# A change to a kernel

A Trainium2 kernel in raw Bass. Each change is traced through the code before it is run; then its result is given, and at the end why.

## The inputs

The reference program's inputs, by name, type and shape:

~~~text
x: float32 [16, 64, 256]
ctx_512: float32 [16, 64, 64]
L0_xattn_Wq: float32 [2048, 256]
L0_xattn_w_kc_q: float32 [16, 128, 192]
L0_xattn_w_kc_kv: float32 [16, 128, 64]
L0_xattn_W_qr: float32 [16, 192, 64]
L0_xattn_W_kr: float32 [16, 64, 64]
L0_xattn_Wo: float32 [256, 2048]
L0_ffn_router_w: float32 [16, 256]
L0_ffn_expert_bias: float32 [16]
L0_ffn_gate_proj: float32 [16, 256, 224]
L0_ffn_up_proj: float32 [16, 256, 224]
L0_ffn_down_proj: float32 [16, 224, 256]
~~~

## The kernel

This version passes the check below. Parts that the changes do not touch are left out, as marked.

~~~python
from contextlib import ExitStack
import numpy as np
# ... lines 3 to 8 stand in the diff
AX = mybir.AxisListType
P = 128
B, S, D = 16, 64, 256
L, DC = 64, 64
H, K, CQ, R = 16, 128, 192, 64
E, F, TOPK = 16, 224, 4
T = B * S // P
IC = D // P
# ... lines 17 to 24 stand in the diff
        def sem(name):
            return es.enter_context(nc.semaphore(name))
        X = sb("X", [P, T, D])
# ... lines 28 to 41 stand in the diff
        KCB = WORK[0:CQ - P, H * K:].rearrange("p (h k) -> p h k", h=H)
        STAGE = sb("STAGE", [P, 2 * H * D])
        WQ = STAGE[:, 0:H * D].rearrange("p (h i) -> p h i", h=H)
        WO = STAGE[:, H * D:].rearrange("p (h i) -> p h i", h=H)
        WD = STAGE[0:FH, :].rearrange("p (e c i) -> p e c i", e=E, c=2)
        KCKV = sb("KCKV", [P, H, DC])
# ... lines 48 to 56 stand in the diff
        MX = sb("MX", [P, 2, NP])
        SM = sb("SM", [P, 2, NP])
        RI = sb("RI", [P, 2, NP])
# ... lines 60 to 62 left out
        RSTD = sb("RSTD", [P, T])
        ST62 = sb("ST62", [P, 6])
        MV2 = sb("MV2", [P, 2])
# ... lines 66 to 78 stand in the diff
        I4F = sb("I4F", [P, TOPK])
        D4 = sb("D4", [P, TOPK])
# ... lines 81 to 89 stand in the diff
        ACT_T = CA[0:FH, :, :].rearrange("p h d -> p (h d)")[:, 0:4 * P].rearrange("p (b c n) -> p b c n", b=2, c=2)
        bank = [es.enter_context(nc.psum_tensor(f"bank{i}", [P, 512], F32)) for i in range(8)]
        ld = {n: sem(f"ld_{n}") for n in ("x", "kv", "const", "qr", "kc0", "kc1", "wq0", "wq1", "kckv", "wo0", "wo1",
                                          "router", "wgu", "wd")}
        absorb_done = sem("absorb_done")
        setup = sem("setup")
        ln_stats, ln_aggr, ln_eps, ln_rstd, ln_done = (sem(n) for n in ("ln_stats", "ln_aggr", "ln_eps", "ln_rstd", "ln_done"))
        ropa, ropb, ropc = sem("rope_cos"), sem("rope_sin"), sem("rope_done")
        xt_done, xt_evac = sem("xt_done"), sem("xt_evac")
        kvt_done, kvt_evac = sem("kvt_done"), sem("kvt_evac")
        c_done, c_evac = sem("c_done"), sem("c_evac")
        ek_done, ek_evac = sem("ek_done"), sem("ek_evac")
        m_done, m_evac = sem("m_done"), sem("m_evac")
        n_done, n_evac = sem("n_done"), sem("n_evac")
        g_done, g_evac_a, g_evac_v = sem("g_done"), sem("g_evac_act"), sem("g_evac_dve")
        s_done, max_done, sub_done, exp_done = sem("s_done"), sem("max_done"), sem("sub_done"), sem("exp_done")
        sum_done, rcp_done, norm_done = sem("sum_done"), sem("rcp_done"), sem("norm_done")
        pt_done, pt_evac = sem("pt_done"), sem("pt_evac")
        bd_ready = sem("bd_ready")
# ... lines 109 to 128 stand in the diff
                h = slice(8 * g, 8 * g + 8)
                sp.dma_start(KCA[:, h, :], kcqT_a[:, h, :]).then_inc(ld[f"kc{g}"], 16)
                sp.dma_start(KCB[:, h, :], kcqT_b[:, h, :]).then_inc(ld[f"kc{g}"], 16)
            for g in range(2):
                sp.dma_start(WQ[:, 8 * g:8 * g + 8, :], wq[:, 8 * g:8 * g + 8, :]).then_inc(ld[f"wq{g}"], 16)
            sp.dma_start(KCKV[:, :, :], kckv).then_inc(ld["kckv"], 16)
            for g in range(2):
# ... lines 136 to 156 stand in the diff
                gp.tensor_tensor(KT1[:, :, lo:lo + hd], KVD[:, :, src:src + hd],
                                 RS[:, lo:lo + hd].unsqueeze(1).to_broadcast([P, B, hd]), ALU.mult).then_inc(ropa, 1)
            gp.tensor_tensor(KR[:, :, :], KVD[:, :, :], RC[:, :].unsqueeze(1).to_broadcast([P, B, DC]),
                             ALU.mult).then_inc(ropa, 1)
            gp.wait_ge(ropa, 3)
            gp.tensor_tensor(KR[:, :, :], KR[:, :, :], KT1[:, :, :], ALU.add).then_inc(ropc, 1)
            gp.wait_ge(setup, 2)
# ... lines 164 to 169 stand in the diff
                gp.tensor_tensor(BD[:, :, :].rearrange("p b (c d) -> p b c d", c=2),
# ... lines 171 to 179 stand in the diff
            tile(0, first=True)
# ... lines 181 to 189 stand in the diff
                return act.activation(dst, src, ACT.Copy)
            for q in range(4):
                act.wait_ge(xt_done, q + 1)
                evac(XNT[:, :, 2 * q * P:(2 * q + 2) * P],
                     bank[q][:, :].rearrange("p (c n) -> p c n", c=IC)).then_inc(xt_evac, 1)
            for q in range(2):
                act.wait_ge(kvt_done, q + 1)
                evac(KVT[:, 8 * q:8 * q + 8, :],
                     bank[4 + q][:, :].rearrange("p (b l) -> p b l", b=8)).then_inc(kvt_evac, 1)
            for g in range(2):
                h = slice(8 * g, 8 * g + 8)
                act.wait_ge(c_done, g + 1)
                evac(CA[:, h, :], bank[g][:, :].rearrange("p (h d) -> p h d", h=8)).then_inc(c_evac, 1)
                evac(CB[:, h, :], bank[2 + g][0:CQ - P, :].rearrange("p (h d) -> p h d", h=8)).then_inc(c_evac, 1)
            for g in range(2):
                act.wait_ge(ek_done, g + 1)
                evac(EK[:, 8 * g:8 * g + 8, :],
                     bank[4 + g][:, :].rearrange("p (h d) -> p h d", h=8)).then_inc(ek_evac, 1)
            for g in range(4):
                act.wait_ge(m_done, g + 1)
                evac(M[:, :, 4 * g:4 * g + 4, :],
                     bank[6 + g % 2][:, :].rearrange("p (c h d) -> p c h d", c=IC, h=4)).then_inc(m_evac, 1)
# ... lines 212 to 218 stand in the diff
                    act.wait_ge(s_done, 2 * t)
                evac(GD[0:64, 4 * g:4 * g + 4, :, 0:64],
                     bank[g][0:64, :].rearrange("p (q b s) -> p q b s", q=4, b=2)).then_inc(g_evac_a, 1)
            def exp(t, b):
                act.wait_ge(sub_done, 2 * t + b + 1)
                act.activation(PR[:, b, :, :], PR[:, b, :, :], ACT.Exp).then_inc(exp_done, 1)
            def pt(t, b, first=False):
                act.wait_ge(pt_done, 2 * t + b + 1)
                if not first:
                    act.wait_ge(ctx_done, 2 * t + b - 1)
                evac(PT[:, b, :], bank[2 + b][:, :]).then_inc(pt_evac, 1)
# ... lines 230 to 236 stand in the diff
                act.wait_ge(rt, 6 * t + 2)
                act.activation(D4[:, :], D4[:, :], ACT.Exp, accum_out=S4[:, :]).then_inc(top_exp, 1)
            def tile(t, first=False, second=False, last=False):
                exp(t, 0)
                exp(t, 1)
                pt(t, 0, first)
                if not last:
                    g_half(t + 1, 0)
                pt(t, 1, first)
                if not last:
                    g_half(t + 1, 1)
                if not first:
                    xt2(t - 1, second)
                    top(t - 1)
# ... lines 251 to 253 left out
            tile(1, second=True)
            with act.Fori(2, T - 1) as t:
                tile(t)
# ... lines 257 to 279 stand in the diff
            for t in range(T):
                dve.bn_stats(ST6[:, t, :], X[:, t, :]).then_inc(ln_stats, 1)
# ... lines 282 to 285 left out
            dve.tensor_scalar(VE[:, :], MV[:, :, 1], EPS, None, ALU.add).then_inc(ln_eps, 1)
            dve.wait_ge(ln_rstd, 1)
# ... lines 288 to 294 stand in the diff
                    dve.wait_ge(s_done, 2 * t)
                dve.tensor_copy(GD[64:128, 4 * g:4 * g + 4, :, 64:128],
                                bank[g][64:128, :].rearrange("p (q b s) -> p q b s", q=4, b=2)).then_inc(g_evac_v, 1)
            def scores(t, b, first=False):
# ... lines 299 to 301 left out
                dve.tensor_reduce(MX[:, b, :], sc, AX.X, ALU.max).then_inc(max_done, 1)
# ... lines 303 to 305 left out
                dve.tensor_tensor(PR[:, b, :, :], sc, MX[:, b, :].unsqueeze(2).to_broadcast([P, NP, L]),
                                  ALU.subtract).then_inc(sub_done, 1)
            def norm(t, b):
                u = 2 * t + b
                dve.wait_ge(exp_done, u + 1)
                dve.tensor_reduce(SM[:, b, :], PR[:, b, :, :], AX.X, ALU.add).then_inc(sum_done, 1)
# ... lines 312 to 314 left out
                dve.tensor_tensor(PR[:, b, :, :], PR[:, b, :, :], RI[:, b, :].unsqueeze(2).to_broadcast([P, NP, L]),
                                  ALU.mult).then_inc(norm_done, 1)
            def latent(t, b, first=False):
                dve.wait_ge(ctx_done, 2 * t + b + 1)
                if not first:
                    dve.wait_ge(out_done, t)
# ... lines 321 to 327 stand in the diff
                xt = X[:, bass.ds(t, 1), :].rearrange("p a i -> p (a i)")
                dve.tensor_tensor(xt, bank[5][:, 0:D], xt, ALU.add).then_inc(x1_done, 1)
                wait_alone(x1_done, t + 1)
# ... lines 331 to 334 left out
                dve.tensor_scalar(VE2[:, :], MV2[:, 1:2], EPS, None, ALU.add).then_inc(l2_eps, 1)
            def norm2(t, first=False):
# ... lines 337 to 348 stand in the diff
                dve.tensor_scalar(D4[:, :], M8[:, 0:TOPK], M8[:, 0:1], None, ALU.subtract).then_inc(rt, 1)
                dve.max_index(I8[:, :], M8[:, :], LG[:, :]).then_inc(rt, 1)
# ... lines 351 to 370 stand in the diff
                    residual(t - 1)
                norm(t, 0)
                norm(t, 1)
                if not first:
                    norm2(t - 1, second)
# ... lines 376 to 423 stand in the diff
            for g in range(2):
                pe.wait_ge(xt_evac, 4)
# ... lines 426 to 429 left out
                last.then_inc(c_done, 1)
# ... lines 431 to 488 left out
                last.then_inc(s_done, 1)
            def transposed(t, b):
# ... lines 491 to 497 stand in the diff
                pe.wait_ge(bd_ready, t + 1)
                if not first or b:
                    pe.wait_ge(ctx_evac, 2 * t + b)
                pe.matmul(bank[4][:, :], BD[:, b, :], PT[:, b, :], start=True, stop=True).then_inc(ctx_done, 1)
# ... lines 502 to 527 stand in the diff
                    project(t - 1, second)
                transposed(t, 0)
                if not last:
                    queries(t + 1, 0)
                attend(t, 0, first)
                transposed(t, 1)
                if not first:
                    route(t - 1, second)
                if not last:
# ... lines 537 to 591 stand in the diff
    from concourse.bass_utils import run_bass_kernel_spmd
    a = {k: np.asarray(v) for k, v in inputs.items()}
# ... lines 594 to 597 left out
    inv = (np.float32(1.0) / np.float32(10000.0) ** (np.arange(0, DC, 2, dtype=np.float32) / np.float32(DC))).astype(np.float32)
    ang = np.arange(L, dtype=np.float32)[:, None] * inv[None, :]
# ... lines 600 to 611 stand in the diff
        "kcqT_b": w("w_kc_q").transpose(2, 0, 1)[P:],
        "wq": w("Wq").reshape(H, K, D).transpose(1, 0, 2),
        "kckv": w("w_kc_kv").transpose(1, 0, 2),
        "woT": w("Wo").reshape(D, H, K).transpose(2, 1, 0),
        "rwT": f("router_w").reshape(E, IC, P).transpose(2, 1, 0),
# ... lines 617 to 630 stand in the diff
~~~

## The check

Each version is built for the chip and then run in the instruction-level simulator with its race detector on. The run must end, and the outputs must be finite and agree with the reference within bounds. A version can fail by a data race, a semaphore race, a deadlock, NaN or inf, wrong values, a read of memory that it has not written, or a refusal by the build. The simulator fills memory that was never written with NaN and refuses most reads of bytes that still belong to an earlier tile.

## Change 1, to the kernel above

~~~diff
--- before.py
+++ after.py
@@ -3,6 +3,8 @@
 import concourse.bass as bass
 from concourse import mybir
 F32 = mybir.dt.float32
+F16 = mybir.dt.float16
+I32 = mybir.dt.int32
 U32 = mybir.dt.uint32
 ALU = mybir.AluOpType
 ACT = mybir.ActivationFunctionType
@@ -17,8 +19,14 @@
 FH = F // 2
 NP = H // 2
 EPS = 1e-5
-def build(nc, x, ctxd, rope_c, rope_s, wqrT, wkrT, kcqT_a, kcqT_b, wq, kckv, woT,
-          rwT, bias, wgu, wd, ident, half, iota, out):
+XR = D + E
+NT = (B * S * TOPK - E) // P + E
+UN = 4
+NG = -(-NT // UN)
+NOWHERE = 8192
+C_IDN, C_ROPE_C, C_ROPE_S, C_HALF, C_IOTA, C_STEP, C_BELOW, C_G, C_TRI, C_END = (
+    int(v) for v in np.cumsum([0, P, DC, DC, 2, P, T, E * E, 1, P]))
+def build(nc, x, ctxd, const, wqrT, wkrT, kcqT_a, kcqT_b, wq, kckv, woT, rwT, bias, wgu, wd, out):
     with ExitStack() as es:
         def sb(name, shape, dt=F32):
             return es.enter_context(nc.sbuf_tensor(name, shape, dt))
@@ -28,14 +36,20 @@
         XN = sb("XN", [P, T, D])
         XNT = sb("XNT", [P, IC, T * P])
         KVD = sb("KVD", [P, B, DC])
-        RC = sb("RC", [P, DC])
-        RS = sb("RS", [P, DC])
-        HALF = sb("HALF", [P, 2])
+        CN = sb("CN", [P, C_END])
+        IDN = CN[:, C_IDN:C_IDN + P]
+        RC = CN[:, C_ROPE_C:C_ROPE_C + DC]
+        RS = CN[:, C_ROPE_S:C_ROPE_S + DC]
+        HALF = CN[:, C_HALF:C_HALF + 2]
+        IOTA = CN[:, C_IOTA:C_IOTA + E]
+        STEP = CN[:, C_STEP:C_STEP + T]
+        BELOW = CN[:, C_BELOW:C_BELOW + E * E].rearrange("p (e f) -> p e f", e=E)
+        GCOL = CN[:, C_G:C_G + 1]
         KR = sb("KR", [P, B, DC])
-        KT1 = sb("KT1", [P, B, DC])
         KVT = sb("KVT", [P, B, L])
         BD = sb("BD", [P, 2, P])
-        WQR = sb("WQR", [R, H, CQ])
+        QREG = sb("QREG", [P, H * CQ])
+        WQR = QREG[0:R, :].rearrange("p (h q) -> p h q", h=H)
         WKR = sb("WKR", [R, H, DC])
         WORK = sb("WORK", [P, 2 * H * K])
         KCA = WORK[:, 0:H * K].rearrange("p (h k) -> p h k", h=H)
@@ -48,9 +62,10 @@
         CA = sb("CA", [P, H, DC])
         CB = sb("CB", [CQ - P, H, DC])
         EK = sb("EK", [P, H, DC])
+        KT1 = EK
         M = sb("M", [P, IC, H, DC])
         N = sb("N", [P, NP, D])
-        GD = sb("GD", [P, NP, 2, P])
+        GD = QREG[:, 0:NP * 2 * P].rearrange("p (q b n) -> p q b n", q=NP, b=2)
         PR = WORK[:, 0:1024].rearrange("p (b q l) -> p b q l", b=2, q=NP)
         PT = WORK[:, 1024:2048].rearrange("p (b n) -> p b n", b=2)
         CT = WORK[:, 2048:3072].rearrange("p (q n) -> p q n", q=NP)
@@ -66,13 +81,11 @@
         VE2 = sb("VE2", [P, 1])
         RSTD2 = sb("RSTD2", [P, 1])
         MH = sb("MH", [P, 1])
-        XN2 = sb("XN2", [P, D])
-        XN2T = XN[:, :, :].rearrange("p t i -> p (t i)").rearrange("p (c n) -> p c n", c=IC)
+        XE = sb("XE", [P, XR])
+        XN2 = XE[:, 0:D]
         XN2C = sb("XN2C", [P, IC, P])
         RW = sb("RW", [P, IC, E])
         BI = sb("BI", [P, E])
-        IDN = sb("IDN", [P, P])
-        IOTA = sb("IOTA", [P, E])
         LG = sb("LG", [P, E])
         M8 = sb("M8", [P, 8])
         I8 = sb("I8", [P, 8], U32)
@@ -81,9 +94,38 @@
         W4 = sb("W4", [P, TOPK])
         S4 = sb("S4", [P, 1])
         R4 = sb("R4", [P, 1])
-        OH = sb("OH", [P, E, TOPK])
-        OW = sb("OW", [P, E, TOPK])
-        WT = sb("WT", [P, T, E])
+        OH = sb("OH", [P, TOPK, E])
+        OW = sb("OW", [P, TOPK, E])
+        MT = sb("MT", [P, E], F16)
+        IOTAH = sb("IOTAH", [P, P], F16)
+        TRI = sb("TRI", [P, P], F16)
+        ONES = sb("ONES", [P, P], F16)
+        RUN = sb("RUN", [P, E])
+        RK = sb("RK", [P, E])
+        RK4 = sb("RK4", [P, TOPK])
+        RI4 = sb("RI4", [P, TOPK], I32)
+        J4 = sb("J4", [P, TOPK], I32)
+        S4I = sb("S4I", [P, TOPK], I32)
+        S4F = sb("S4F", [P, TOPK])
+        EJ4 = sb("EJ4", [P, TOPK])
+        TOK = sb("TOK", [P, 1])
+        OHS = sb("OHS", [P, TOPK, P], F16)
+        VEJ = sb("VEJ", [P, TOPK, P], F16)
+        CMP = sb("CMP", [P, E, T])
+        TE = sb("TE", [P, E])
+        CUM = sb("CUM", [P, E, E])
+        CI = sb("CI", [P, E])
+        FL = sb("FL", [P, 2, E])
+        EG = sb("EG", [P, 4])
+        TAB = sb("TAB", [1, 2, P], I32)
+        INVF = sb("INVF", [P, P + 1])
+        INVZ = sb("INVZ", [P, P + 1])
+        SLOT = sb("SLOT", [P, P + 1, 2], U32)
+        IDX = sb("IDX", [P, UN, 2], U32)
+        XG = XN[:, 0:5, :].rearrange("p t i -> p (t i)")[:, 0:UN * XR].rearrange("p (u i) -> p u i", u=UN)
+        XGT = XN[:, 5:7, :].rearrange("p t (c n) -> p t c n", c=IC)
+        YW = sb("YW", [P, 2, D])
+        ZERO = sb("ZERO", [P, D])
         WGU = sb("WGU", [P, E, IC, 2 * F])
         SG = WORK[:, 3072:3072 + 2 * F].rearrange("p (b f) -> p b f", b=2)
         AC = WORK[:, 3584:3584 + 2 * F].rearrange("p (b f) -> p b f", b=2)
@@ -109,20 +151,27 @@
         ctx_done, ctx_evac = sem("ctx_done"), sem("ctx_evac")
         out_done, x1_done = sem("out_done"), sem("x1_done")
         l2_stats, l2_aggr, l2_eps, l2_rstd, l2_done = (sem(n) for n in ("l2_stats", "l2_aggr", "l2_eps", "l2_rstd", "l2_done"))
-        xt2_done, xt2_evac, xt2_kept = sem("xt2_done"), sem("xt2_evac"), sem("xt2_kept")
+        xt2_done, xt2_evac = sem("xt2_done"), sem("xt2_evac")
+        ej_done, tok_done, rk_read = sem("ej_done"), sem("tok_done"), sem("rk_read")
         lg_done, lg_read, rt = sem("lg_done"), sem("lg_read"), sem("router_step")
         top_exp, xtra, wt_done = sem("top_exp"), sem("weights_step"), sem("weights_done")
+        casts, mt_done, rk_done, rk = sem("casts"), sem("mt_done"), sem("rk_done"), sem("rank_step")
+        ohs_done, inv_done, tb, tab_done, tab_ready = sem("ohs_done"), sem("inv_done"), sem("table_step"), sem("tab_done"), sem("tab_ready")
+        slots_ready, row_stored, x1_stored, zeroed = sem("slots_ready"), sem("row_stored"), sem("x1_stored"), sem("zeroed")
+        idx_ready, gathered = sem("idx_ready"), [sem(f"gathered{k}") for k in range(UN)]
+        xg_done, xg_evac = sem("xg_done"), sem("xg_evac")
+        scaled, added, merged = sem("scaled"), [sem("added_even"), sem("added_odd")], sem("merged")
         gu_done, silu_done, act_done = sem("gu_done"), sem("silu_done"), sem("act_done")
         at_done, at_evac = sem("at_done"), sem("at_evac")
-        y_done, y_added = sem("y_done"), sem("y_added")
-        stored = sem("stored")
+        y_done = sem("y_done")
+        rows = nc.dram_tensor("rows", (B * S, XR), F32, kind="Internal").ap()
+        odd = nc.dram_tensor("odd", (B * S, D), F32, kind="Internal").ap()
         block = es.enter_context(nc.Block())
         @block.sync
         def _(sp):
             sp.dma_start(X[:, :, :], x).then_inc(ld["x"], 16)
             sp.dma_start(KVD[:, :, :], ctxd).then_inc(ld["kv"], 16)
-            for dst, src in ((RC, rope_c), (RS, rope_s), (IDN, ident), (HALF, half)):
-                sp.dma_start(dst[:, :], src).then_inc(ld["const"], 16)
+            sp.dma_start(CN[:, :], const).then_inc(ld["const"], 16)
             sp.dma_start(WQR[:, :, :], wqrT).then_inc(ld["qr"], 16)
             sp.dma_start(WKR[:, :, :], wkrT).then_inc(ld["qr"], 16)
             for g in range(2):
@@ -136,21 +185,25 @@
                 sp.dma_start(WO[:, 8 * g:8 * g + 8, :], woT[:, 8 * g:8 * g + 8, :]).then_inc(ld[f"wo{g}"], 16)
             for dst, src in ((RW, rwT),):
                 sp.dma_start(dst[:, :, :], src).then_inc(ld["router"], 16)
-            for dst, src in ((BI, bias), (IOTA, iota)):
-                sp.dma_start(dst[:, :], src).then_inc(ld["router"], 16)
+            sp.dma_start(BI[:, :], bias).then_inc(ld["router"], 16)
             sp.dma_start(WGU[:, :, :, :], wgu).then_inc(ld["wgu"], 16)
             sp.wait_ge(m_done, 4)
             sp.wait_ge(n_done, 4)
             sp.dma_start(WD, wd).then_inc(ld["wd"], 16)
-            sp.wait_ge(y_added, E * T)
-            sp.dma_start(out, X[:, :, :]).then_inc(stored, 16)
-            sp.wait_ge(stored, 16)
+            sp.wait_ge(setup, 3)
+            sp.dma_start(odd.rearrange("(t p) i -> p t i", p=P), ZERO[:, :].unsqueeze(1).to_broadcast([P, T, D])).then_inc(zeroed, 16)
+            with sp.Fori(0, T) as t:
+                sp.wait_ge(x1_done, t + 1)
+                sp.dma_start(out[bass.ts(t, P), :], X[:, bass.ds(t, 1), :].rearrange("p a i -> p (a i)")).then_inc(x1_stored, 16)
+                sp.wait_ge(wt_done, t + 1)
+                sp.wait_ge(l2_done, t + 1)
+                sp.dma_start(rows[bass.ts(t, P), :], XE[:, :]).then_inc(row_stored, 16)
         @block.gpsimd
         def _(gp):
             gp.memset(MH[:, :], -0.5).then_inc(setup, 1)
-            gp.memset(GD[:, :, :, :], 0.0).then_inc(setup, 1)
+            gp.memset(ZERO[:, :], 0.0).then_inc(setup, 1)
             gp.wait_ge(ld["kv"], 16)
-            gp.wait_ge(ld["const"], 64)
+            gp.wait_ge(ld["const"], 16)
             hd = DC // 2
             for lo in (0, hd):
                 src = hd - lo
@@ -164,6 +217,8 @@
             gp.wait_ge(ln_eps, 1)
             gp.tensor_tensor(RSTD[:, :], VE[:, :], MH[:, :].to_broadcast([P, T]), ALU.pow).then_inc(ln_rstd, 1)
             gp.wait_ge(ropc, 1)
+            gp.wait_ge(c_done, 2)
+            gp.memset(GD[:, :, :, :], 0.0).then_inc(setup, 1)
             def tile(t, first=False):
                 if not first:
                     gp.wait_ge(ctx_done, 2 * t)
@@ -171,9 +226,6 @@
                                  KR[:, bass.ds(2 * t, 2), :].unsqueeze(2).to_broadcast([P, 2, 2, DC]),
                                  HALF[:, :].unsqueeze(1).unsqueeze(3).to_broadcast([P, 2, 2, DC]),
                                  ALU.mult).then_inc(bd_ready, 1)
-            def keep(t):
-                gp.wait_ge(xt2_evac, t + 1)
-                gp.tensor_copy(XN2T[:, :, bass.ts(t, P)], XN2C[:, :, :]).then_inc(xt2_kept, 1)
             def rstd2(t):
                 gp.wait_ge(l2_eps, t + 1)
                 gp.tensor_tensor(RSTD2[:, :], VE2[:, :], MH[:, :], ALU.pow).then_inc(l2_rstd, 1)
@@ -181,9 +233,44 @@
             with gp.Fori(1, T) as t:
                 tile(t)
                 rstd2(t - 1)
-                keep(t - 1)
             rstd2(T - 1)
-            keep(T - 1)
+            gp.wait_ge(row_stored, 16 * T)
+            gp.wait_ge(x1_stored, 16 * T)
+            gp.wait_ge(zeroed, 16)
+            def value(n):
+                return n if isinstance(n, int) else gp.to_reg(n)
+            def gather(n, k):
+                n = value(n)
+                gp.wait_ge(zeroed, 16)
+                gp.wait_ge(idx_ready, n)
+                gp.indirect_dma_start(out=XG[:, k, :], out_offset=None, in_=rows,
+                                      in_offset=bass.IndirectOffsetOnAxis(ap=IDX[:, k, 0:1], axis=0)).then_inc(gathered[k], 16)
+            def add(g, n, k, first=False):
+                g1, n = value(g + 1), value(n)
+                gp.wait_ge(zeroed, 16)
+                gp.wait_ge(scaled, g1)
+                if not first:
+                    gp.wait_ge(added[k % 2], n)
+                gp.indirect_dma_start(out=out if k % 2 == 0 else odd,
+                                      out_offset=bass.IndirectOffsetOnAxis(ap=IDX[:, k, 1:2], axis=0),
+                                      in_=YW[:, k % 2, :], in_offset=None, bounds_check=B * S - 1, oob_is_err=False,
+                                      compute_op=ALU.add).then_inc(added[k % 2], 16)
+            for k in range(UN - 1):
+                gather(k + 1, k)
+            def body(q, first=False, last=False):
+                for k in range(UN):
+                    if k == 0 or not last:
+                        gather(UN * q + k + UN, (k + UN - 1) % UN)
+                    add(UN * q + k, 32 * q + 16 * (k // 2), k, first and k < 2)
+            body(0, first=True)
+            with gp.Fori(1, NG - 1) as q:
+                body(q)
+            body(NG - 1, last=True)
+            for k in range(2):
+                gp.wait_ge(added[k], 16 * NG * UN // 2)
+            gp.dma_start(out.rearrange("(t p) i -> p t i", p=P), odd.rearrange("(t p) i -> p t i", p=P),
+                         accum_op=ALU.add).then_inc(merged, 16)
+            gp.wait_ge(merged, 16)
         @block.scalar
         def _(act):
             def evac(dst, src):
@@ -212,7 +299,7 @@
             for j in range(4):
                 act.wait_ge(n_done, j + 1)
                 evac(N[:, 2 * j:2 * j + 2, :], bank[j][:, :].rearrange("p (h o) -> p h o", h=2)).then_inc(n_evac, 1)
-            act.wait_ge(setup, 2)
+            act.wait_ge(setup, 3)
             def g_half(t, g, first=False):
                 act.wait_ge(g_done, 2 * t + g + 1)
                 if not first:
@@ -230,7 +317,6 @@
             def xt2(t, first=False):
                 act.wait_ge(xt2_done, t + 1)
                 if not first:
-                    act.wait_ge(xt2_kept, t)
                     act.wait_ge(lg_done, t)
                 evac(XN2C[:, :, :], bank[6][:, 0:IC * P].rearrange("p (c n) -> p c n", c=IC)).then_inc(xt2_evac, 1)
             def top(t):
@@ -257,23 +343,45 @@
             tile(T - 1, last=True)
             xt2(T - 1)
             top(T - 1)
-            def expert(e, first=False):
-                for t in range(T + 1):
-                    if t < T:
-                        act.wait_ge(gu_done, T * e + t + 1)
-                        if not first or t >= 2:
-                            act.wait_ge(act_done, T * e + t - 1)
-                        act.activation(SG[:, t % 2, :], bank[t % 2][:, 0:F], ACT.Silu).then_inc(silu_done, 1)
-                    if t > 0:
-                        u = t - 1
-                        act.wait_ge(at_done, T * e + u + 1)
-                        if not first or u >= 2:
-                            act.wait_ge(y_done, T * e + u - 1)
-                        evac(ACT_T[:, u % 2, :, :],
-                             bank[2 + u % 2][0:FH, 0:2 * P].rearrange("p (c n) -> p c n", c=2)).then_inc(at_evac, 1)
-            expert(0, True)
-            with act.Fori(1, E) as e:
-                expert(e)
+            act.wait_ge(tab_ready, 1)
+            act.wait_ge(slots_ready, 1)
+            def index(col, k):
+                act.activation(IDX[:, k, :], SLOT[:, bass.ds(col, 1), :].rearrange("p a i -> p (a i)"), ACT.Copy).then_inc(idx_ready, 1)
+            def column(g):
+                return act.value_load(TAB[0:1, 1:2, bass.ds(g, 1)].rearrange("p a b -> p (a b)"), min_val=0, max_val=P)
+            for k in range(UN - 1):
+                index(column(k), k)
+            def rows_t(g, k, n, first=False):
+                act.wait_ge(xg_done, g + 1)
+                if not first or k >= 2:
+                    act.wait_ge(gu_done, g - 1)
+                evac(XGT[:, k % 2, :, :], bank[k % 2][:, 0:IC * P].rearrange("p (c n) -> p c n", c=IC)).then_inc(xg_evac, 1)
+            def silu(g, k, first=False):
+                act.wait_ge(gu_done, g + 1)
+                if not first or k >= 2:
+                    act.wait_ge(act_done, g - 1)
+                act.activation(SG[:, k % 2, :], bank[2 + k % 2][:, 0:F], ACT.Silu).then_inc(silu_done, 1)
+            def act_t(g, k, first=False):
+                act.wait_ge(at_done, g + 1)
+                if not first or k >= 2:
+                    act.wait_ge(y_done, g - 1)
+                evac(ACT_T[:, k % 2, :, :], bank[4 + k % 2][0:FH, 0:2 * P].rearrange("p (c n) -> p c n", c=2)).then_inc(at_evac, 1)
+            def body(q, first=False, last=False):
+                for k in range(UN):
+                    g = UN * q + k
+                    if k == 0 or not last:
+                        m = (k + UN - 1) % UN
+                        col = column(g + UN - 1)
+                        if not first or k > 0:
+                            act.wait_ge(added[m % 2], 32 * q + 16 * ((k + 1) // 2))
+                        index(col, m)
+                    rows_t(g, k, 0, first)
+                    silu(g, k, first)
+                    act_t(g, k, first)
+            body(0, first=True)
+            with act.Fori(1, NG - 1) as q:
+                body(q)
+            body(NG - 1, last=True)
         @block.vector
         def _(dve):
             dve.wait_ge(ld["x"], 16)
@@ -288,7 +396,7 @@
             for t in range(T):
                 dve.tensor_scalar(XN[:, t, :], X[:, t, :], MV[:, t, 0:1], RSTD[:, t:t + 1],
                                   ALU.subtract, ALU.mult).then_inc(ln_done, 1)
-            dve.wait_ge(setup, 2)
+            dve.wait_ge(setup, 3)
             def g_half(t, g, first=False):
                 dve.wait_ge(g_done, 2 * t + g + 1)
                 if not first:
@@ -321,7 +429,7 @@
                 dve.tensor_copy(CT[:, :, 64 * b:64 * b + 64],
                                 bank[4][:, :].rearrange("p (q s) -> p q s", q=NP)).then_inc(ctx_evac, 1)
             def wait_alone(s, n):
-                dve.wait_ge(setup, 2)
+                dve.wait_ge(setup, 3)
                 dve.wait_ge(s, n)
             def residual(t):
                 dve.wait_ge(out_done, t + 1)
@@ -337,12 +445,13 @@
                 dve.wait_ge(l2_rstd, t + 1)
                 if not first:
                     dve.wait_ge(xt2_done, t)
+                    dve.wait_ge(row_stored, 16 * t)
                 xt = X[:, bass.ds(t, 1), :].rearrange("p a i -> p (a i)")
                 dve.tensor_scalar(XN2[:, :], xt, MV2[:, 0:1], RSTD2[:, :], ALU.subtract, ALU.mult).then_inc(l2_done, 1)
             def router(t):
                 r = 6 * t
                 dve.wait_ge(lg_done, t + 1)
-                dve.tensor_tensor(LG[:, :], bank[7][:, 0:E], BI[:, :], ALU.add).then_inc(lg_read, 1)
+                dve.tensor_tensor(LG[:, :], bank[5][:, 0:E], BI[:, :], ALU.add).then_inc(lg_read, 1)
                 wait_alone(lg_read, t + 1)
                 dve.max(M8[:, :], LG[:, :]).then_inc(rt, 1)
                 dve.wait_ge(rt, r + 1)
@@ -351,20 +460,51 @@
                 dve.wait_ge(rt, r + 3)
                 dve.tensor_copy(I4F[:, :], I8[:, 0:TOPK]).then_inc(rt, 1)
                 dve.wait_ge(rt, r + 4)
-                dve.tensor_tensor(OH[:, :, :], IOTA[:, :].unsqueeze(2).to_broadcast([P, E, TOPK]),
-                                  I4F[:, :].unsqueeze(1).to_broadcast([P, E, TOPK]), ALU.is_equal).then_inc(rt, 1)
+                dve.tensor_tensor(OH[:, :, :], IOTA.unsqueeze(1).to_broadcast([P, TOPK, E]),
+                                  I4F[:, :].unsqueeze(2).to_broadcast([P, TOPK, E]), ALU.is_equal).then_inc(rt, 1)
+                dve.wait_ge(rt, r + 5)
+                with nc.allow_low_precision(reason="a sum of at most one 1 is exact"):
+                    dve.tensor_reduce(MT[:, :], OH[:, :, :].rearrange("p k e -> p e k"), AX.X, ALU.add).then_inc(mt_done, 1)
                 dve.wait_ge(top_exp, t + 1)
                 dve.reciprocal(R4[:, :], S4[:, :]).then_inc(rt, 1)
                 dve.wait_ge(rt, r + 6)
                 dve.tensor_scalar(W4[:, :], D4[:, :], R4[:, :], None, ALU.mult).then_inc(xtra, 1)
                 dve.wait_ge(xtra, 2 * t + 1)
-                dve.tensor_tensor(OW[:, :, :], OH[:, :, :], W4[:, :].unsqueeze(1).to_broadcast([P, E, TOPK]),
+                dve.tensor_tensor(OW[:, :, :], OH[:, :, :], W4[:, :].unsqueeze(2).to_broadcast([P, TOPK, E]),
                                   ALU.mult).then_inc(xtra, 1)
                 dve.wait_ge(xtra, 2 * t + 2)
-                dve.tensor_reduce(WT[:, bass.ds(t, 1), :].rearrange("p a e -> p (a e)"), OW[:, :, :], AX.X,
-                                  ALU.add).then_inc(wt_done, 1)
+                dve.tensor_reduce(XE[:, D:XR], OW[:, :, :].rearrange("p k e -> p e k"), AX.X, ALU.add).then_inc(wt_done, 1)
                 dve.wait_ge(wt_done, t + 1)
-            def tile(t, first=False, second=False, last=False):
+            def rank(t, first=False):
+                r = 7 * t
+                dve.wait_ge(rk_done, t + 1)
+                dve.tensor_tensor(RK[:, :], bank[6][:, 256:256 + E], RUN[:, :], ALU.add).then_inc(rk, 1)
+                dve.wait_ge(rk, r + 1)
+                dve.tensor_tensor(RUN[:, :], bank[6][:, 256 + E:256 + 2 * E], RUN[:, :], ALU.add).then_inc(rk_read, 1)
+                dve.tensor_tensor(OW[:, :, :], OH[:, :, :], RK[:, :].unsqueeze(1).to_broadcast([P, TOPK, E]),
+                                  ALU.mult).then_inc(rk, 1)
+                dve.wait_ge(rk, r + 2)
+                dve.tensor_reduce(RK4[:, :], OW[:, :, :], AX.X, ALU.add).then_inc(rk, 1)
+                dve.wait_ge(rk, r + 3)
+                dve.tensor_copy(RI4[:, :], RK4[:, :]).then_inc(rk, 1)
+                dve.wait_ge(rk, r + 4)
+                dve.tensor_scalar(J4[:, :], RI4[:, :], 7, None, ALU.arith_shift_right).then_inc(rk, 1)
+                dve.tensor_scalar(S4I[:, :], RI4[:, :], P - 1, None, ALU.bitwise_and).then_inc(rk, 1)
+                dve.wait_ge(rk, r + 6)
+                dve.tensor_copy(S4F[:, :], S4I[:, :]).then_inc(rk, 1)
+                dve.scalar_tensor_tensor(EJ4[:, :], I4F[:, :], float(T), J4[:, :], ALU.mult, ALU.add).then_inc(ej_done, 1)
+                dve.wait_ge(rk, r + 7)
+                if not first:
+                    dve.wait_ge(inv_done, t)
+                for k in range(TOPK):
+                    dve.tensor_scalar(OHS[:, k, :], IOTAH[:, :], S4F[:, k:k + 1], None, ALU.is_equal).then_inc(ohs_done, 1)
+                dve.wait_ge(ej_done, t + 1)
+                for k in range(TOPK):
+                    dve.tensor_scalar(VEJ[:, k, :], IOTAH[:, :], EJ4[:, k:k + 1], TOK[:, :],
+                                      ALU.is_equal, ALU.mult).then_inc(ohs_done, 1)
+                dve.wait_ge(ohs_done, 8 * t + 8)
+                dve.tensor_scalar(TOK[:, :], TOK[:, :], float(P), None, ALU.add).then_inc(tok_done, 1)
+            def tile(t, first=False, second=False, last=False, third=False):
                 scores(t, 0, first)
                 scores(t, 1, first)
                 if not first:
@@ -376,48 +516,88 @@
                 if not last:
                     g_half(t + 1, 0)
                 latent(t, 0, first)
+                if not (first or second):
+                    rank(t - 2, third)
                 if not last:
                     g_half(t + 1, 1)
                 if not first:
                     router(t - 1)
                 latent(t, 1, first)
-            dve.wait_ge(ld["router"], 48)
+            dve.tensor_copy(IOTAH[:, :], CN[:, C_IOTA:C_IOTA + P]).then_inc(casts, 1)
+            dve.tensor_copy(TRI[:, :], CN[:, C_TRI:C_TRI + P]).then_inc(casts, 1)
+            dve.memset(ONES[:, :], 1.0).then_inc(casts, 1)
+            dve.memset(RUN[:, :], 0.0).then_inc(casts, 1)
+            dve.memset(INVF[:, P:P + 1], 0.0).then_inc(casts, 1)
+            dve.tensor_scalar(TOK[:, :], GCOL, 1.0, None, ALU.add).then_inc(casts, 1)
+            dve.wait_ge(casts, 6)
+            dve.wait_ge(ld["router"], 32)
             g_half(0, 0, True)
             g_half(0, 1, True)
             tile(0, first=True)
             tile(1, second=True)
-            with dve.Fori(2, T - 1) as t:
+            tile(2, third=True)
+            with dve.Fori(3, T - 1) as t:
                 tile(t)
             tile(T - 1, last=True)
             residual(T - 1)
             norm2(T - 1)
+            rank(T - 2)
             router(T - 1)
-            def expert(e, first=False):
-                for t in range(T + 2):
-                    if t < T:
-                        dve.wait_ge(silu_done, T * e + t + 1)
-                        if not first or t >= 2:
-                            dve.wait_ge(at_done, T * e + t - 1)
-                        dve.tensor_tensor(AC[:, t % 2, :], SG[:, t % 2, :], bank[t % 2][:, F:2 * F], ALU.mult).then_inc(act_done, 1)
-                    if t > 1:
-                        u = t - 2
-                        dve.wait_ge(y_done, T * e + u + 1)
-                        if not first:
-                            dve.wait_ge(y_added, T * (e - 1) + u + 1)
-                        dve.scalar_tensor_tensor(X[:, u, :], bank[4 + u % 2][:, 0:D],
-                                                 WT[:, u, bass.ds(e, 1)] if not first else WT[:, u, 0:1],
-                                                 X[:, u, :], ALU.mult, ALU.add).then_inc(y_added, 1)
-            expert(0, True)
-            with dve.Fori(1, E) as e:
-                expert(e)
+            rank(T - 1)
+            dve.wait_ge(rk_read, T)
+            steps = [0]
+            def table(ins):
+                steps[0] += 1
+                ins.then_inc(tb, 1)
+                dve.wait_ge(tb, steps[0])
+            table(dve.tensor_tensor(CMP[:, :, :], RUN[:, :].unsqueeze(2).to_broadcast([P, E, T]),
+                                    STEP.unsqueeze(1).to_broadcast([P, E, T]), ALU.is_gt))
+            table(dve.tensor_reduce(TE[:, :], CMP[:, :, :], AX.X, ALU.add))
+            table(dve.tensor_tensor(CUM[:, :, :], TE[:, :].unsqueeze(1).to_broadcast([P, E, E]), BELOW, ALU.mult))
+            table(dve.tensor_reduce(CI[:, :], CUM[:, :, :], AX.X, ALU.add))
+            table(dve.tensor_tensor(CI[:, :], CI[:, :], TE[:, :], ALU.add))
+            table(dve.tensor_scalar(FL[:, 0, :], CI[:, :], GCOL, None, ALU.is_le))
+            table(dve.tensor_tensor(FL[:, 1, :], FL[:, 0, :], TE[:, :], ALU.mult))
+            table(dve.tensor_reduce(EG[:, 0:2], FL[:, :, :], AX.X, ALU.add))
+            table(dve.scalar_tensor_tensor(EG[:, 2:3], EG[:, 0:1], float(T), EG[:, 1:2], ALU.mult, ALU.subtract))
+            table(dve.tensor_scalar(EG[:, 3:4], EG[:, 2:3], GCOL, float(P), ALU.add, ALU.min))
+            table(dve.tensor_scalar(EG[:, 2:3], EG[:, 0:1], float(E - 1), None, ALU.min))
+            dve.wait_ge(tab_done, 1)
+            dve.tensor_copy(TAB[:, :, :], bank[6][0:1, 0:2 * P].rearrange("p (a n) -> p a n", a=2)).then_inc(tab_ready, 1)
+            dve.wait_ge(inv_done, T)
+            table(dve.tensor_copy(INVF[:, 0:P], bank[7][:, 0:P]))
+            table(dve.tensor_scalar(INVZ[:, :], INVF[:, :], 0.0, float(NOWHERE), ALU.is_equal, ALU.mult))
+            table(dve.tensor_scalar(SLOT[:, :, 0], INVF[:, :], -1.0, 0.0, ALU.add, ALU.max))
+            dve.scalar_tensor_tensor(SLOT[:, :, 1], INVF[:, :], -1.0, INVZ[:, :], ALU.add, ALU.add).then_inc(slots_ready, 1)
+            def product(g, k, first=False):
+                dve.wait_ge(silu_done, g + 1)
+                if not first or k >= 2:
+                    dve.wait_ge(at_done, g - 1)
+                dve.tensor_tensor(AC[:, k % 2, :], SG[:, k % 2, :], bank[2 + k % 2][:, F:2 * F], ALU.mult).then_inc(act_done, 1)
+            def weigh(g, k, n, first=False):
+                e = dve.value_load(TAB[0:1, 0:1, bass.ds(g, 1)].rearrange("p a b -> p (a b)"), min_val=0, max_val=E - 1)
+                dve.wait_ge(y_done, g + 1)
+                if not first:
+                    dve.wait_ge(added[k % 2], n)
+                dve.tensor_scalar(YW[:, k % 2, :], bank[6 + k % 2][:, 0:D], XG[:, k, bass.ds(D + e, 1)], None, ALU.mult).then_inc(scaled, 1)
+            def body(q, first=False, last=False):
+                for k in range(UN):
+                    g = UN * q + k
+                    product(g, k, first)
+                    weigh(g, k, 32 * q + 16 * (k // 2), first and k < 2)
+            dve.wait_ge(tab_ready, 1)
+            body(0, first=True)
+            with dve.Fori(1, NG - 1) as q:
+                body(q)
+            body(NG - 1, last=True)
         @block.tensor
         def _(pe):
-            pe.wait_ge(ld["const"], 64)
+            pe.wait_ge(ld["const"], 16)
             for t in range(T):
                 pe.wait_ge(ln_done, t + 1)
                 for c in range(IC):
                     last = pe.transpose(bank[t // 2][:, c * 2 * P + (t % 2) * P:c * 2 * P + (t % 2 + 1) * P],
-                                        XN[:, t, c * P:(c + 1) * P], IDN[:, :])
+                                        XN[:, t, c * P:(c + 1) * P], IDN)
                 if t % 2:
                     last.then_inc(xt_done, 1)
             pe.wait_ge(ld["qr"], 32)
@@ -491,7 +671,7 @@
                 pe.wait_ge(norm_done, 2 * t + b + 1)
                 for j in range(4):
                     last = pe.transpose(bank[2 + b][:, j * P:(j + 1) * P],
-                                        PR[:, b, 2 * j:2 * j + 2, :].rearrange("p q l -> p (q l)"), IDN[:, :])
+                                        PR[:, b, 2 * j:2 * j + 2, :].rearrange("p q l -> p (q l)"), IDN)
                 last.then_inc(pt_done, 1)
             def attend(t, b, first=False):
                 pe.wait_ge(pt_evac, 2 * t + b + 1)
@@ -502,26 +682,37 @@
             def project(t, first=False):
                 pe.wait_ge(ctx_evac, 2 * t + 2)
                 if not first:
-                    pe.wait_ge(x1_done, t)
+                    pe.wait_ge(lg_read, t)
                 for q in range(NP):
                     last = pe.matmul(bank[5][:, 0:D], CT[:, q, :], N[:, q, :], start=(q == 0), stop=(q == NP - 1))
                 last.then_inc(out_done, 1)
             def route(t, first=False):
                 pe.wait_ge(l2_done, t + 1)
                 if not first:
+                    pe.wait_ge(rk_read, t)
                     pe.wait_ge(xt2_evac, t)
                 for c in range(IC):
-                    last = pe.transpose(bank[6][:, c * P:(c + 1) * P], XN2[:, c * P:(c + 1) * P], IDN[:, :])
+                    last = pe.transpose(bank[6][:, c * P:(c + 1) * P], XN2[:, c * P:(c + 1) * P], IDN)
                 last.then_inc(xt2_done, 1)
             def logits(t, first=False):
                 pe.wait_ge(xt2_evac, t + 1)
                 if not first:
                     pe.wait_ge(lg_read, t)
                 for c in range(IC):
-                    last = pe.matmul(bank[7][:, 0:E], XN2C[:, c, :], RW[:, c, :],
+                    last = pe.matmul(bank[5][:, 0:E], XN2C[:, c, :], RW[:, c, :],
                                      start=(c == 0), stop=(c == IC - 1))
                 last.then_inc(lg_done, 1)
-            def tile(t, first=False, second=False, last=False):
+            def ranks(t):
+                pe.wait_ge(mt_done, t + 1)
+                pe.matmul(bank[6][:, 256:256 + E], TRI[:, :], MT[:, :], start=True, stop=True)
+                pe.matmul(bank[6][:, 256 + E:256 + 2 * E], ONES[:, :], MT[:, :], start=True, stop=True).then_inc(rk_done, 1)
+            def invert(t, first=False, last=False):
+                pe.wait_ge(ohs_done, 8 * t + 8)
+                for k in range(TOPK):
+                    m = pe.matmul(bank[7][:, 0:P], OHS[:, k, :], VEJ[:, k, :], start=(first and k == 0),
+                                  stop=(last and k == TOPK - 1))
+                m.then_inc(inv_done, 1)
+            def tile(t, first=False, second=False, last=False, third=False):
                 scores(t, 0, first)
                 scores(t, 1, first)
                 if not first:
@@ -537,55 +728,79 @@
                     queries(t + 1, 1)
                 if not first:
                     logits(t - 1, second)
+                if not (first or second):
+                    invert(t - 2, third)
                 attend(t, 1, first)
+                if not first:
+                    ranks(t - 1)
             pe.wait_ge(m_evac, 4)
             pe.wait_ge(n_evac, 4)
-            pe.wait_ge(ld["router"], 48)
+            pe.wait_ge(ld["router"], 32)
             queries(0, 0, True)
             queries(0, 1, True)
             tile(0, first=True)
             tile(1, second=True)
-            with pe.Fori(2, T - 1) as t:
+            tile(2, third=True)
+            with pe.Fori(3, T - 1) as t:
                 tile(t)
             tile(T - 1, last=True)
             project(T - 1)
             route(T - 1)
             logits(T - 1)
+            invert(T - 2)
+            ranks(T - 1)
+            invert(T - 1, last=True)
+            pe.wait_ge(tb, 11)
+            pe.matmul(bank[6][0:1, 0:P], EG[:, 2:3], IDN, start=True, stop=True)
+            pe.matmul(bank[6][0:1, P:2 * P], EG[:, 3:4], IDN, start=True, stop=True).then_inc(tab_done, 1)
+            pe.wait_ge(tab_ready, 1)
             pe.wait_ge(ld["wgu"], 16)
             pe.wait_ge(ld["wd"], 16)
-            pe.wait_ge(xt2_kept, T)
-            def expert(e, first=False):
-                for t in range(T + 2):
-                    if t < T:
-                        if not first or t >= 2:
-                            pe.wait_ge(act_done, T * e + t - 1)
-                        for c in range(IC):
-                            w = WGU[:, 0, c, :] if first else WGU[:, bass.ds(e, 1), c, :].rearrange("p a f -> p (a f)")
-                            last = pe.matmul(bank[t % 2][:, 0:2 * F], XN2T[:, c, t * P:(t + 1) * P], w,
-                                             start=(c == 0), stop=(c == IC - 1))
-                        last.then_inc(gu_done, 1)
-                    if 1 <= t <= T:
-                        u = t - 1
-                        pe.wait_ge(act_done, T * e + u + 1)
-                        if not first or u >= 2:
-                            pe.wait_ge(at_evac, T * e + u - 1)
-                        for c in range(2):
-                            last = pe.transpose(bank[2 + u % 2][0:FH, c * P:(c + 1) * P],
-                                                AC[:, u % 2, c * FH:(c + 1) * FH], IDN[:, :])
-                        last.then_inc(at_done, 1)
-                    if t > 1:
-                        u = t - 2
-                        pe.wait_ge(at_evac, T * e + u + 1)
-                        if not first or u >= 2:
-                            pe.wait_ge(y_added, T * e + u - 1)
-                        for c in range(2):
-                            w = WD[:, 0, c, :] if first else WD[:, bass.ds(e, 1), c, :].rearrange("p a f -> p (a f)")
-                            last = pe.matmul(bank[4 + u % 2][:, 0:D], ACT_T[:, u % 2, c, :], w,
-                                             start=(c == 0), stop=(c == 1))
-                        last.then_inc(y_done, 1)
-            expert(0, True)
-            with pe.Fori(1, E) as e:
-                expert(e)
+            def turn(g, k, n, first=False):
+                pe.wait_ge(gathered[k], n)
+                if not first or k >= 2:
+                    pe.wait_ge(xg_evac, g - 1)
+                for c in range(IC):
+                    last = pe.transpose(bank[k % 2][:, c * P:(c + 1) * P], XG[:, k, c * P:(c + 1) * P], IDN)
+                last.then_inc(xg_done, 1)
+            def gate_up(g, k, e, first=False):
+                pe.wait_ge(xg_evac, g + 1)
+                if not first or k >= 2:
+                    pe.wait_ge(act_done, g - 1)
+                for c in range(IC):
+                    last = pe.matmul(bank[2 + k % 2][:, 0:2 * F], XGT[:, k % 2, c, :],
+                                     WGU[:, bass.ds(e, 1), c, :].rearrange("p a f -> p (a f)"),
+                                     start=(c == 0), stop=(c == IC - 1))
+                last.then_inc(gu_done, 1)
+            def turn_act(g, k, first=False):
+                pe.wait_ge(act_done, g + 1)
+                if not first or k >= 2:
+                    pe.wait_ge(at_evac, g - 1)
+                for c in range(2):
+                    last = pe.transpose(bank[4 + k % 2][0:FH, c * P:(c + 1) * P], AC[:, k % 2, c * FH:(c + 1) * FH], IDN)
+                last.then_inc(at_done, 1)
+            def down(g, k, e, first=False):
+                pe.wait_ge(at_evac, g + 1)
+                if not first or k >= 2:
+                    pe.wait_ge(scaled, g - 1)
+                for c in range(2):
+                    last = pe.matmul(bank[6 + k % 2][:, 0:D], ACT_T[:, k % 2, c, :],
+                                     WD[:, bass.ds(e, 1), c, :].rearrange("p a f -> p (a f)"),
+                                     start=(c == 0), stop=(c == 1))
+                last.then_inc(y_done, 1)
+            def body(q, first=False, last=False):
+                es_ = [pe.value_load(TAB[0:1, 0:1, bass.ds(UN * q + k, 1)].rearrange("p a b -> p (a b)"), min_val=0, max_val=E - 1)
+                       for k in range(UN)]
+                for k in range(UN):
+                    g = UN * q + k
+                    turn(g, k, 16 * q + 16, first)
+                    gate_up(g, k, es_[k], first)
+                    turn_act(g, k, first)
+                    down(g, k, es_[k], first)
+            body(0, first=True)
+            with pe.Fori(1, NG - 1) as q:
+                body(q)
+            body(NG - 1, last=True)
 _OUT = ((B, S, D), "float32")
 def kernel(**inputs):
     import concourse.bacc as bacc
@@ -600,12 +815,19 @@
     cos = np.repeat(np.cos(ang), 2, axis=-1).astype(np.float32)
     sin = np.repeat(np.sin(ang), 2, axis=-1).astype(np.float32)
     sin[:, :DC // 2] *= -1.0
+    below = np.tril(np.ones((E, E), np.float32), -1)
+    ahead = np.triu(np.ones((P, P), np.float32), 1)
+    const = np.concatenate([np.eye(P, dtype=np.float32), np.concatenate([cos, cos]), np.concatenate([sin, sin]),
+                            np.repeat(np.eye(2, dtype=np.float32), P // 2, axis=0),
+                            np.tile(np.arange(P, dtype=np.float32), (P, 1)),
+                            np.tile(np.arange(T, dtype=np.float32) * P, (P, 1)),
+                            np.tile(below.reshape(1, E * E), (P, 1)),
+                            np.arange(P, dtype=np.float32).reshape(P, 1), ahead], axis=1)
     kvd = a["ctx_512"].transpose(1, 0, 2)
     arrays = {
         "x": a["x"].reshape(T, P, D).transpose(1, 0, 2),
         "ctxd": np.concatenate([kvd, kvd], axis=0),
-        "rope_c": np.concatenate([cos, cos], axis=0),
-        "rope_s": np.concatenate([sin, sin], axis=0),
+        "const": const,
         "wqrT": w("W_qr").transpose(2, 0, 1),
         "wkrT": w("W_kr").transpose(2, 0, 1),
         "kcqT_a": w("w_kc_q").transpose(2, 0, 1)[:P],
@@ -617,14 +839,11 @@
         "bias": np.concatenate([f("expert_bias").reshape(1, E)] * P, axis=0),
         "wgu": np.concatenate([f("gate_proj"), f("up_proj")], axis=2).reshape(E, IC, P, 2 * F).transpose(2, 0, 1, 3),
         "wd": f("down_proj").reshape(E, 2, FH, D).transpose(2, 0, 1, 3),
-        "ident": np.eye(P, dtype=np.float32),
-        "half": np.repeat(np.eye(2, dtype=np.float32), P // 2, axis=0),
-        "iota": np.concatenate([np.arange(E, dtype=np.float32).reshape(1, E)] * P, axis=0),
     }
     arrays = {k: np.ascontiguousarray(v) for k, v in arrays.items()}
     nc = bacc.Bacc("TRN2", target_bir_lowering=False, num_devices=1)
     args = [nc.dram_tensor(k, v.shape, mybir.dt.from_np(v.dtype), kind="ExternalInput").ap() for k, v in arrays.items()]
-    res = nc.dram_tensor("out", (P, T, D), F32, kind="ExternalOutput").ap()
+    res = nc.dram_tensor("out", (B * S, D), F32, kind="ExternalOutput").ap()
     build(nc, *args, res)
     r = run_bass_kernel_spmd(nc, [arrays], core_ids=[0])
-    return r.results[0]["out"].transpose(1, 0, 2).reshape(B, S, D)
+    return r.results[0]["out"].reshape(B, S, D)
~~~

### Trace

1. Hunks in order.
- Constants: XR=272, NT=4080//128+16=47, UN=4, NG=12 (48 groups). One packed constant CN.
- Buffers: GD moves into QREG (with WQR), KT1 aliases EK, XG and XGT lie over XN, and rank, inverse and table buffers are added.
- Semaphores: `xt2_kept`, `y_added` and `stored` go; rank, table, gather and add semaphores arrive. DRAM `rows` and `odd` are added.
- sync: stores X tiles to `out`, XE rows to `rows`, zeroes `odd`. gpsimd: GD memset moved, gathers, accumulating scatters, merge.
- scalar, vector, tensor: expert loops replaced by a loop over groups; logits move to bank 5, ranks to bank 6 columns 256:288, the inverse to bank 7.
- Host: `const`, and output (1024, 256).

2. Constant offsets: 0, 128, 192, 256, 258, 386, 394, 650, 651, 779. The host concatenates 128+64+64+2+128+8+256+1+128=779 in the same order. DVE reads CN at IOTAH without a `const` wait of its own, but `dve.wait_ge(setup, 3)` needs the GD memset, which follows `gp.wait_ge(ld["const"], 16)`. Ordered.

3. Space, in bytes per partition. X, XN, XNT 24576; KVD, KR, KVT 12288; BD 1024; QREG 12288; WKR 4096; WORK 16384; STAGE 32768; KCKV, CA, CB, EK 16384; M, N 16384; WGU 57344: 193536. CN 3116, softmax statistics 192, layer-norm pieces about 364, XE 1088, XN2C 1024, router pieces about 376, OH and OW 512: about 200208. The new ones from MT to ZERO add about 11076 (YW 2048, OHS and VEJ 2048, SLOT 1032, TAB 1024, CUM 1024, ZERO 1024, INVF and INVZ 1032, fp16 constants 768, and small ones). Total near 211284 against about 208 KiB usable by the Trainium skill's SBUF page. About 1.7 KB remain. Rounding each small tensor to 32 bytes would take only some hundreds; three sizes sit in unseen lines but follow from their use.

4. Does GD overwrite WQR too early? `gp.wait_ge(c_done, 2)` precedes the memset, and WQR with WKR makes CA/CB by matmuls, whose completion is `c_done`. GD takes 2048 of 3072 columns. The consumers now wait `setup` 3. DVE meets that only after its layer norm, so `c_done` does not depend on what it holds back.

5. Does EK overwrite KT1 while the rope reads it? ACT writes EK after its `kvt_done` waits. KVT is the transpose of the context keys; its PE wait on `ropc` is in omitted lines, so this order is not printed.

6. Router pipeline for deadlock, middle trip t=4. DVE runs norm2(3), g_half(5,0), latent(4,0), rank(2), g_half(5,1), router(3), latent(4,1). PE runs attend(4,0), transposed(4,1), route(3), queries(5,1), logits(3), invert(2), attend(4,1), ranks(3). route(3) waits `rk_read` 3, from rank(2); rank(2) needs `rk_done` 3 from ranks(2) in trip 3 and `inv_done` 2 from invert(1) in trip 3. router(3) needs logits(3), and ranks(3) needs router(3). No cycle. First trips: rank(0) and invert(0) are in tile 2. Tail: route(7) needs rank(6), which follows norm2(7); invert(6) then ranks(7) then invert(7) match rank(6), router(7), rank(7).

7. Banks 5 and 6. project(t) waits `lg_read` t, and logits(t) follows route(t), which waited `l2_done`, after the residual read. In bank 6, ranks(t) comes after logits(t) waited `xt2_evac`, so ACT has finished its read; route(t+1) waits `rk_read`, which is counted on the second DVE read, itself behind `rk` r+1. No two engines meet. Bank 7 takes only invert, with `start=(first and k == 0)`, so the other matmuls, in other banks, leave its bits alone.

8. DVE reuse in rank: `rk` has seven increments per tile (RK, OW, RK4, RI4, J4, S4I, S4F) against r=7t. J4 and EJ4 are guarded by `rk` r+6 and `ej_done`; OHS/VEJ by `inv_done`; OH and I4F still hold tile t, because rank(t) precedes router(t+1). Is TOK safe? `tok_done` is never waited for. The next read is a whole tile later, after many DVE waits, among them ones for later DVE increments that travel through PE (`g_evac_v`, then scores). The skill says DVE is strict FIFO and that one intervening op removed the measured stale read. A detector that demanded the tensor's own semaphore would object; FIFO completion closes it.

9. XE: row store t waits `wt_done` and `l2_done`; norm2(t) waits `row_stored` 16t before rewriting, and router(t) follows norm2(t) on DVE. One row store is in flight, so its count is clear. `x1_stored` is waited for only at 128.

10. Values. TRI counts earlier tokens, RUN adds former tiles; slot=rank&127, column=8e+(rank>>7)<128. TOK reaches 1024, exact in fp16. CI is inclusive, EG counts finished experts, the column is 8e-before+g, at least 128 when all are finished, cut to 128, the zero column. Empty slots gather row 0 and scatter to 8191, beyond `bounds_check` 1023. Tokens in one tile belong to one expert, hence unique. `tb` has 11 steps before PE's `pe.wait_ge(tb, 11)`.

11. Group loop. gather 5 into slot 0 needs `idx_ready` 5, from an index that waits `added[0]` 16: add 0 is done, hence turn 0 and weigh 0 too. At q=1, k=0, slot 3 waits `added[1]` 32, which is add 3. The last group gathers n=48 from `column(47)`. `add` waits 32q+16(k//2), so adds into `out` or `odd` are serial and no count mixes. YW waits the same number.

12. PE and ACT in the groups: banks 0/1, 2/3, 4/5, 6/7 alternate and wait `xg_evac`, `act_done`, `at_evac`, `scaled` at g-1, the count after group g-2. 448 columns fit a bank. XG needs 1088 of 1280 columns. Deadlock at k: ACT waits add g-1, whose weigh needs down(g-1) from its previous trip. Clear.

13. DRAM: gathers follow `row_stored` 128, adds follow `x1_stored` 128 and `zeroed`, and the merge waits `added` 192×2=16·24 each. No unordered access is found.

14. Legality: fp16 matmul pairs match, pointer scalars are fp32 pairs, the accumulating DMAs are on gpsimd, and MT's reduction is under `allow_low_precision`. The mixed int32/fp32 EJ4 operation converts on read.

15. Nothing certain fails. The riskiest new access is gather into XG/IDX slot reuse, closed by `act.wait_ge(added[m % 2], ...)`; the residue is TOK and tight space. Forecast: it passes.

Verdict before the run: it passes the check (chance of passing: 76 in 100).

### Result

The version passed the check.

## Why change 1 passed

A near version deadlocked:

~~~text
DeadlockException: Deadlock detected!
simulate(): machine quiescent with 42 timeline(s) still parked — deadlock:
  core 0 I-138: parked on SemWait { wait: SyncWait { sync_type: semaphore, id: 155, ant_name: Some("l2_eps"), wait_mode: sem_ge_reg, wait_value: None, wait_reg: Some("Pool_Pool___fori_122_i_snap_125") }, receive_overhead_ns: 35 }
  core 0 I-2112: parked on SemWait { wait: SyncWait { sync_type: semaphore, id: 162, ant_name: Some("rk_read"), wait_mode: sem_ge_imm, wait_value: Some(1), wait_reg: None }, receive_overhead_ns: 29 }
[cut]
~~~

From that version to this one (the hunks that bear on the fault; 2 others are left out):

~~~diff
--- before.py
+++ after.py
@@ -475,7 +479,7 @@
                 r = 7 * t
                 dve.wait_ge(rk_done, t + 1)
-                dve.tensor_tensor(RK[:, :], bank[5][:, 256:256 + E], RUN[:, :], ALU.add).then_inc(rk, 1)
+                dve.tensor_tensor(RK[:, :], bank[6][:, 256:256 + E], RUN[:, :], ALU.add).then_inc(rk, 1)
                 dve.wait_ge(rk, r + 1)
-                dve.tensor_tensor(RUN[:, :], bank[5][:, 256 + E:256 + 2 * E], RUN[:, :], ALU.add).then_inc(rk_read, 1)
+                dve.tensor_tensor(RUN[:, :], bank[6][:, 256 + E:256 + 2 * E], RUN[:, :], ALU.add).then_inc(rk_read, 1)
                 dve.tensor_tensor(OW[:, :, :], OH[:, :, :], RK[:, :].unsqueeze(1).to_broadcast([P, TOPK, E]),
                                   ALU.mult).then_inc(rk, 1)
@@ -513,8 +517,8 @@
                     g_half(t + 1, 0)
                 latent(t, 0, first)
+                if not (first or second):
+                    rank(t - 2, third)
                 if not last:
                     g_half(t + 1, 1)
-                if not (first or second):
-                    rank(t - 2, third)
                 if not first:
                     router(t - 1)
@@ -679,5 +683,5 @@
                 pe.wait_ge(ctx_evac, 2 * t + 2)
                 if not first:
-                    pe.wait_ge(rk_read, t)
+                    pe.wait_ge(lg_read, t)
                 for q in range(NP):
                     last = pe.matmul(bank[5][:, 0:D], CT[:, q, :], N[:, q, :], start=(q == 0), stop=(q == NP - 1))
@@ -686,4 +690,5 @@
                 pe.wait_ge(l2_done, t + 1)
                 if not first:
+                    pe.wait_ge(rk_read, t)
                     pe.wait_ge(xt2_evac, t)
                 for c in range(IC):
@@ -700,6 +705,6 @@
             def ranks(t):
                 pe.wait_ge(mt_done, t + 1)
-                pe.matmul(bank[5][:, 256:256 + E], TRI[:, :], MT[:, :], start=True, stop=True)
-                pe.matmul(bank[5][:, 256 + E:256 + 2 * E], ONES[:, :], MT[:, :], start=True, stop=True).then_inc(rk_done, 1)
+                pe.matmul(bank[6][:, 256:256 + E], TRI[:, :], MT[:, :], start=True, stop=True)
+                pe.matmul(bank[6][:, 256 + E:256 + 2 * E], ONES[:, :], MT[:, :], start=True, stop=True).then_inc(rk_done, 1)
             def invert(t, first=False, last=False):
                 pe.wait_ge(ohs_done, 8 * t + 8)
~~~

The place most open to breaking is the cross-wait between the PE queue and the DVE queue over rank results.

In the near version ranks shared bank 5 with `project`, so `project(t)` carried `pe.wait_ge(rk_read, t)`. The message shows I-2112 parked on `rk_read` with immediate 1. That fits `project(1)`, in the peeled `tile(2, third=True)`. The count 1 comes from `rank(0)`, later in the same DVE tile, after `residual(1)`. `residual` first runs `dve.wait_ge(out_done, t + 1)`, that is 2, which only `project(1)` supplies: a cycle. Pool's `l2_eps` wait starves likely because `residual` must run first.

Now ranks use bank 6, `project(1)` waits `lg_read` 1, given by `router(0)` one tile earlier, and `route(1)` waits `rk_read` 1. PE reaches it after `attend(2, 0)`, so DVE's `latent(2, 0)` can finish. `rank(0)` then needs only `ranks(0)` from PE's tile 1.

Its place before `g_half(t + 1, 1)` matters: that half needs `queries(t + 1, 1)`, which PE issues after `route`; with the old order the new `route` wait would likely cycle (not run). The deciding rule comes from the code and message: a wait must not need an increment behind its own dependents in another in-order queue.

On a chip. No chip run of this version is shown, and a pass in the simulator leaves that open.

The trace in hindsight. The forecast was right. Step 6 decided it: trip 4's order and the `rk_read`, `rk_done`, `inv_done` counts hold.

Step 7 is false: "Bank 7 takes only invert". M's groups use `bank[6 + g % 2]`, and `down` uses `bank[6 + k % 2]`. The reuse is ordered: `down` follows `act_done`, issued after DVE waited for its bank-7 copy.

Step 8 is too short in its close: "FIFO completion closes it". The VectorE page says same-engine order does not make a read after write safe; the waits for later DVE increments that the step also named are what carries it. Its "a whole tile later" fails in the tail, where only the DVE ops and waits of `router(T - 1)` stand between `rank(T - 2)` and `rank(T - 1)`.

Step 5 rested on left-out lines; step 4's use of WQR does partly. The build settles that the space suffices; the result settles both steps and TOK for the simulator only.

To carry over. When a PSUM bank gains a second user in a pipelined loop, place the new wait on the next writer and check that the reader's increment does not sit, on its in-order engine, behind something that writer must first supply, starting with the peeled trips.
